# A change to a kernel

A Trainium2 kernel in raw Bass. Each change is traced through the code before it is run; then its result is given, and at the end why.

## The inputs

From the reference program:

~~~python
kernel_name = 'mk_macaron_d4_jaxref_r8_8adc66'
~~~

The reference program's inputs, by name, type and shape:

~~~text
L0_attn_x: float32 [4, 512, 128]
L0_attn_w_qkv: float32 [384, 128]
L0_attn_w_out: float32 [128, 128]
L0_attn_rel_emb: float32 [129, 8]
L0_ffn_input_patterns: float32 [1024, 128]
L0_ffn_process_input_weights: float32 [512, 1024]
L0_ffn_process_values: float32 [512, 64]
L0_ffn_output_input_weights: float32 [1024, 64]
L0_ffn_output_patterns: float32 [1024, 128]
L1_attn_Wq: float32 [128, 128]
L1_attn_Wk: float32 [128, 128]
L1_attn_Wv: float32 [128, 128]
L1_attn_Wo: float32 [128, 128]
L1_attn_Wb: float32 [128, 16]
L1_attn_bb: float32 [16]
L1_ffn_in_proj_w: float32 [384, 128]
L1_ffn_in_proj_b: float32 [384]
L1_ffn_out_proj_w: float32 [128, 128]
L1_ffn_out_proj_b: float32 [128]
L1_ffn_gate_w: float32 [8, 128]
L1_ffn_gate_b: float32 [8]
L1_ffn_expert_w: float32 [8, 128, 128]
L1_ffn_expert_b: float32 [8, 128]
L1_ffn_ln1_w: float32 [128]
L1_ffn_ln1_b: float32 [128]
L1_ffn_ln2_w: float32 [128]
L1_ffn_ln2_b: float32 [128]
L2_attn_Wqkv: float32 [384, 128]
L2_attn_Wout: float32 [128, 128]
L2_ffn_router_w: float32 [128, 8]
L2_ffn_router_b: float32 [8]
L2_ffn_w1: float32 [8, 128, 1024]
L2_ffn_b1: float32 [8, 1024]
L2_ffn_w2: float32 [8, 512, 128]
L2_ffn_b2: float32 [8, 128]
L3_attn_Wq: float32 [128, 128]
L3_attn_bq: float32 [128]
L3_attn_Wk: float32 [128, 128]
L3_attn_bk: float32 [128]
L3_attn_Wv: float32 [128, 128]
L3_attn_bv: float32 [128]
L3_attn_Wo: float32 [128, 128]
L3_attn_bo: float32 [128]
L3_ffn_wqkv: float32 [2, 128, 1536]
L3_ffn_q_scale: float32 [2, 64]
L3_ffn_k_scale: float32 [2, 64]
L3_ffn_wo: float32 [2, 512, 128]
L3_ffn_ln_g: float32 [2, 128]
L3_ffn_ln_b: float32 [2, 128]
L3_ffn_w1: float32 [2, 128, 682]
L3_ffn_b1: float32 [2, 682]
L3_ffn_w2: float32 [2, 341, 128]
L3_ffn_b2: float32 [2, 128]
~~~

## The kernel

This version passes the check below. Parts that the changes do not touch are left out, as marked.

~~~python
from contextlib import ExitStack, contextmanager
import numpy as np
import concourse.bass as bass
from concourse import mybir
F32 = mybir.dt.float32
BF16 = mybir.dt.bfloat16
I32 = mybir.dt.int32
ALU = mybir.AluOpType
ACT = mybir.ActivationFunctionType
AX = mybir.AxisListType
P = 128
B, L, D = 4, 512, 128
NT = L // P
# ... lines 14 to 19 left out
DEPTH, LH, LHD, WIN = 2, 8, 64, 64
# ... lines 21 to 23 left out
REL = 32
MAX_REL = 64
RW = 256
# ... lines 27 to 33 left out
LEVELS = [
    [("ident", P), ("tri", P), ("causalT", P), ("blockdiag", P), ("tri8", NE * NE), ("rope_cos", NT * 4),
     ("rope_sin", NT * 4), ("neg_half", NT), ("half", NT * 32), ("ones", P),
# ... lines 37 to 63 left out
    def up(self, by=1):
# ... lines 65 to 97 left out
        self.note, self.filled, self.taken = notes, notes("filled"), notes("taken")
# ... lines 99 to 106 left out
    after, parts = stream
# ... lines 108 to 181 left out
def normalize(nc, m, lane, src, dst, ready=None, gain=None, shift=None, out_T=None, col_gain=None, col_shift=None):
# ... lines 183 to 185 left out
    def vector(dve):
# ... lines 187 to 190 left out
        for t in range(NT):
            nc.vector.bn_stats(w.st6[:, t, :], src[:, t, :]).then_inc(norm_step, 1)
# ... lines 193 to 204 left out
        for t in range(NT):
            ins = nc.vector.tensor_scalar(dst[:, t, :], src[:, t, :], w.mv[:, t, 0:1], w.rstd[:, t:t + 1],
# ... lines 207 to 211 left out
        if gain is not None:
            yield 4.5
            dve.wait_ge(norm_step, n.up(NT))
            nc.vector.tensor_tensor(dst, dst, gain.unsqueeze(1).to_broadcast([P, NT, D]), ALU.mult).then_inc(norm_step, 1)
            yield 5.5
            dve.wait_ge(norm_step, n.up())
            nc.vector.tensor_tensor(dst, dst, shift.unsqueeze(1).to_broadcast([P, NT, D]),
# ... lines 219 to 223 left out
    def tensor(pe):
# ... lines 225 to 227 left out
        for t in range(NT):
            pe.wait_ge(norm_ready, NT if gain is not None else t + 1)
            ins = nc.tensor.transpose(lane.at[:, t * P:(t + 1) * P], dst[:, t, :], m.weight["ident"])
# ... lines 231 to 244 left out
def turn_tok(nc, m, lane, src, out_T, ready):
    f = lane.fills(1)
    def tensor(pe):
# ... lines 248 to 251 left out
        for t in range(NT):
            ins = nc.tensor.transpose(lane.at[:, t * P:(t + 1) * P], src[:, t, :], m.weight["ident"])
# ... lines 254 to 259 left out
def project_heads(nc, m, lane, a, srcs, row, q_dst, k_dst, V, q_scale):
# ... lines 261 to 273 left out
    def scalar(act):
        for t in range(NT):
# ... lines 276 to 281 left out
            nc.scalar.copy(v_heads(V)[:, t, :, 0:HD],
                           lane.at[:, 2 * D:3 * D].rearrange("p (h e) -> p h e", h=H)).then_inc(lane.taken, 1)
    def gpsimd(pool):
        yield 0.0
        free(pool)
        nc.gpsimd.memset(v_heads(V)[:, :, :, HD:HD + 1], 1.0)
        nc.gpsimd.memset(V[:, :, 9 * H:VW], 0.0)
# ... lines 289 to 346 left out
def half_rows(a, h):
    rows = slice(64 * (h % 2), 64 * (h % 2) + 64)
    return a.QK[rows, h // 2, 0:L], a.QK[rows, h // 2, L:2 * L]
def copy_q(copy, a, pair, src):
    for e in range(2):
        ins = copy(a.QX[64 * e:64 * e + 64, q_slot(2 * pair + e), :], src[64 * e:64 * e + 64, :])
# ... lines 353 to 364 left out
def turn_stacks(nc, m, lane, a, stkk, ready, cleared=None, once=False, on_vector=(1, 3, 5, 7)):
    f = lane.fills(8)
    def tensor(pe):
        for pair in range(8):
# ... lines 369 to 373 left out
            for side, stk in enumerate((a.stkq, stkk)):
                for t in range(NT):
                    ins = nc.tensor.transpose(lane.atb[:, side * L + t * P:side * L + (t + 1) * P],
                                              pair_of(stk, t, pair), m.identb)
            ins.then_inc(lane.filled, 1)
    def take(eng, copy, pair):
# ... lines 380 to 385 left out
        copy_q(copy, a, pair, lane.atb[:, 0:L])
        copy(a.KX[:, pair, :], lane.atb[:, L:2 * L]).then_inc(lane.taken, 1)
# ... lines 388 to 470 left out
def out_project(nc, m, lane, ot, oT, weight, row, dst, add, ready):
# ... lines 472 to 492 left out
    def vector(dve):
        yield 4.0
        dve.wait_ge(lane.filled, f + 2)
        nc.vector.tensor_tensor(dst.rearrange("p t d -> p (t d)"), lane.at, add.rearrange("p t d -> p (t d)"),
# ... lines 497 to 562 left out
class Ranks:
# ... lines 564 to 586 left out
    def pick(self, dve, k, vals, dst):
        dve.wait_ge(self.counted, self.chunks)
        return self.nc.vector.scalar_tensor_tensor(out=dst, in0=self.out[:, 0:self.chunks], scalar=float(k + 1), in1=vals,
                                                   op0=ALU.is_lt, op1=ALU.mult)
CI, CP = NI // P, NP_ // P
def l0_ffn_pre(nc, m, lane, a, b, l):
# ... lines 593 to 596 left out
    N = len(banks)
# ... lines 598 to 618 left out
    def scalar(act):
        for i in range(CI + 2):
            yield T * i + 1.0 + (1.0 if i >= CI else 0.0)
            act.wait_ge(lane.filled, f + i + 1)
            if i < CI:
                if i >= 2:
                    act.wait_ge(lane.taken, f + i - 1)
                nc.scalar.activation(w.row[:, (i % 2) * L:(i % 2 + 1) * L], at[i], ACT.Gelu,
                                     accum_out=w.acc[:, i:i + 1]).then_inc(lane.taken, 1)
            else:
                nc.scalar.copy(w.row[:, (i - CI) * L:(i - CI + 1) * L], at[i]).then_inc(lane.taken, 1)
# ... lines 630 to 640 left out
def l0_ffn_core(nc, m, note, a, b, l, before):
# ... lines 642 to 683 left out
    def scalar(act):
        yield 10.7
        act.wait_ge(row_in, 1)
        nc.scalar.activation(w.row, bank(m, 0), ACT.Gelu, scale=1.0 / L).then_inc(row, 1)
# ... lines 688 to 723 left out
def l0_ffn_post(nc, m, lane, a, b, l):
# ... lines 725 to 745 left out
    def scalar(act):
        for i in range(2):
            yield 3.0 * i + 1.7
            act.wait_ge(lane.filled, f + i + 1)
            nc.scalar.copy(w.row[:, i * L:(i + 1) * L], lane.at).then_inc(lane.taken, 1)
# ... lines 751 to 765 left out
def attend8(nc, m, note, a, kind, before):
    GROUPS = H // 4
    if kind == FULL:
        first = [[(2 * c + e, qt, 0, L)] for c in range(2) for qt in range(NT) for e in range(2)]
        second = [[(j, kt, 0, L)] for kt in range(NT) for j in range(4)]
    elif kind == CAUSAL:
# ... lines 772 to 775 left out
        second = [[(j, kt, kt * P, L)] for kt in range(2) for j in range(4)]
        second += [[(j, 2, 2 * P, L) for j in (2 * c, 2 * c + 1)] for c in range(2)]
        second += [[(j, 3, 3 * P, L) for j in range(4)]]
# ... lines 779 to 786 left out
    SCORES, RING, OUT = (0, 1), (2, 3, 4), 5
    NS, NR = len(SCORES), len(RING)
# ... lines 789 to 791 left out
    prob8 = m.core[:, 0:PROBS * L].rearrange("p (s n) -> p s n", s=PROBS)
# ... lines 793 to 814 left out
    def tensor(pe):
# ... lines 816 to 872 left out
        def weigh(f):
# ... lines 874 to 879 left out
            for kt in kinds[u]:
                for i in range(g * N2, (g + 1) * N2):
                    for n, (h, own, s, z) in enumerate(second_unit(i)):
# ... lines 883 to 885 left out
                        ins = nc.tensor.matmul(m.ps[32 * j:32 * j + 32, OUT, s:z], a.V[:, kt, 9 * h:9 * h + 32],
# ... lines 887 to 914 left out
    def vector(dve):
        for i in range(total1):
# ... lines 917 to 921 left out
            src = m.ps[:, SCORES[i % NS], 0:len(unit) * unit[0][3]]
            if len(unit) > 1:
                src = src.rearrange("p (a b) -> p a b", a=len(unit))
            nc.vector.tensor_reduce(nm_of(unit), src, AX.X, ALU.max, negate=True).then_inc(negmax, 1)
# ... lines 926 to 941 left out
    def scalar(act):
        def take_q(g, n):
            at = turn_at(g, n)
            act.wait_ge(ring_in, at + 1)
            if kind != FULL:
                copy_q(nc.scalar.copy, a, 2 * g + n, m.psb[:, RING[at % NR], 0:L]).then_inc(ring_out, 1)
            else:
                nc.scalar.copy(a.QK[:, 2 * g + n, 0:L], m.psb[:, RING[at % NR], 0:L]).then_inc(ring_out, 1)
# ... lines 950 to 965 left out
            if i == 0:
                left(act, "probabilities")
            if i >= PROBS:
                act.wait_ge(av, done_by(i - PROBS))
            nc.scalar.activation(prob8[:, i % PROBS, 0:w], m.ps[:, RING[at % NR], 0:w], ACT.Exp).then_inc(ring_out, 1)
            if i >= N2 + 3 and (i - 3) % N2 == 0:
                give_out((i - 3) // N2 - 1)
        yield LEAD + total2 + 0.5
        for g in range(max(0, (total2 - 4) // N2), GROUPS):
            give_out(g)
    def done(eng):
        eng.wait_ge(o_out, GROUPS)
    def maxima_out(eng):
        eng.wait_ge(negmax, total1)
    def maxima_split(eng):
        eng.wait_ge(max_split, GROUPS)
    def ring_empty(eng):
        eng.wait_ge(ring_out, total2 + 2 * GROUPS)
    def weighed_all(eng):
        eng.wait_ge(av, GROUPS * NW)
    leaves = Left("attend8", done, **{"score banks": maxima_out, "maxima": maxima_split, "ring": ring_empty,
                                      "probabilities": weighed_all})
    return [(LEAD + total2 + 1.0, dict(tensor=tensor, vector=vector, gpsimd=gpsimd, scalar=scalar))], done, leaves
def l0_attn_pre(nc, m, lane, a, b, l):
    s = m.pre
    normalize(nc, m, lane, m.x[b], s.h, out_T=s.hT)
    raw = s.raw.rearrange("p t (s n) -> p t s n", s=2)
    ready = project_heads(nc, m, lane, a, [(s.hT, m.weight["l0_qkv"], 0, 3 * D)], None, raw[:, :, 0], raw[:, :, 1], a.V,
                          -HD ** -0.5)
    stacked = stack_parts(nc, m, lane, a, s.raw_heads, a.stkq, s.stkk, s.res, ready)
    stacks_turned = turn_stacks(nc, m, lane, a, s.stkk, stacked)
    f = lane.fills(4)
    stored, moved, none_set = lane.note("stored"), lane.note("moved"), lane.note("none_set")
    shear = m.shear[a.p]
    def tensor(pe):
        for r in range(4):
            yield 3.0 * r
            pe.wait_ge(lane.taken, f + r)
            for i in range(4):
                for qt in range(NT):
                    h = 2 * (4 * (r % 2) + i) + r // 2
                    at = (NT * i + qt) * REL
                    ins = nc.tensor.matmul(lane.at[:, at:at + REL], a.QX[:, q_slot(h), qt * P:(qt + 1) * P],
                                           m.EX, start=True, stop=True)
            ins.then_inc(lane.filled, 1)
    def scalar(act):
        for r in range(4):
            yield 3.0 * r + 2.0
            act.wait_ge(lane.filled, f + r + 1)
            nc.scalar.copy(s.rel[:, r, :], lane.at).then_inc(lane.taken, 1)
    def vector(dve):
        yield 0.0
        dve.wait_ge(*stacks_turned)
        nc.vector.memset(a.Vs[0:32, 0, :], 0.0).then_inc(none_set, 1)
    def sync(sp):
        yield 0.1
        sp.wait_ge(*stacks_turned)
        sp.dma_start(a.Vs[32:128, :, :], a.V[0:96, :, :]).then_inc(moved, 16)
        sp.dma_start(a.Vs[0:32, 1:NT, :], a.V[96:128, 0:NT - 1, :]).then_inc(moved, 16)
        n = NT * 4
        for r in range(4):
            yield 3.0 * r + 3.0
            if r == 0 and b < 2:
                sp.wait_ge(m.shear_set[a.p], 16 * m.shear_parts)
            sp.wait_ge(lane.taken, f + r + 1)
            base = RW + r * n * P * RW
            dst = shear[base:base + n * P * RW].rearrange("(h i w) -> i h w", h=n, w=RW)[:, :, 0:REL]
            sp.dma_start(dst, s.rel[:, r, :].rearrange("p (h r) -> p h r", h=n)).then_inc(stored, 16)
    lane.add(14.0, tensor=tensor, scalar=scalar, sync=sync, vector=vector)
    def done(eng):
        eng.wait_ge(stored, 16 * 4)
        eng.wait_ge(moved, 16 * 2)
        eng.wait_ge(none_set, 1)
    return done
def l0_attn_core(nc, m, note, a, b, l, before):
    units = [(g, half) for g in range(4) for half in range(2)]
    U = len(units)
    BQ, BK = 32, 64
    NPR, NTS, NREL = 3, 3, 2
    TURN, WEIGH = 2, 3
    S, PT, O = (0, 1), (2, 3), (4, 5)
    scores, added, least, shifted, exps, turned, pT_ready, av, o_out = (note(n) for n in (
        "scores", "added", "least", "shifted", "exps", "turned", "pT_ready", "av", "o_out"))
    rel_in = [note(f"rel{i}") for i in range(NREL)]
# ... lines 1050 to 1060 stand in the diff
        return m.nm[:, 8 * i:8 * i + 8]
    def sync(sp):
        for g in range(4):
# ... lines 1064 to 1078 stand in the diff
            out = bank(m, S[i % 2])
            if i >= 2:
                pe.wait_ge(added, i - 1)
            if half == 0:
                nc.tensor.matmul(out[:, 0:BK], m.identb, m.far, start=True, stop=True)
            for n, at, _, _ in blocks(half):
                for j in range(4):
                    q, k = score_rows(a, 4 * g + j)
                    keys = (k[:, 0:BQ].unsqueeze(1).to_broadcast([P, 2, BQ]) if n == 0 else
                            k[:, BQ * (n - 1):BQ * (n + 1)])
                    ins = nc.tensor.matmul(out[BQ * j:BQ * (j + 1), at:at + BK], q[:, BQ * n:BQ * (n + 1)], keys,
                                           start=n > 0, stop=True, skip_group_check=True)
            ins.then_inc(scores, 1)
        def turn(u):
            pe.wait_ge(exps, u + 1)
            if u >= 2:
                pe.wait_ge(pT_ready, u - 1)
            for r in range(4):
                ins = nc.tensor.transpose(m.ps[:, PT[u % 2], r * P:(r + 1) * P], prob[:, u % NPR, r * P:(r + 1) * P],
                                          m.weight["ident"])
            ins.then_inc(turned, 1)
        def weigh(u):
            g, half = units[u]
            pe.wait_ge(pT_ready, u + 1)
            if half == 0 and g >= 1:
                pe.wait_ge(o_out, g)
            for n, at, v, row in blocks(half):
                for j in range(4):
                    h = 4 * g + j
                    col = at // P * P + BQ * j
                    to = BQ * (n // 4 * 2 + n % 2)
                    ins = nc.tensor.matmul(m.ps[BQ * j:BQ * (j + 1), O[row // BK], to:to + BQ], v[row:row + BK, 9 * h:9 * h + 32],
                                           pT[row:row + BK, u % NTS, col:col + BQ], start=True, stop=True)
            ins.then_inc(av, 1)
        for i in range(U + WEIGH):
            if i < U:
                yield i
                score(i)
            if TURN <= i < U + TURN:
                yield i + 0.3
                turn(i - TURN)
            if i >= WEIGH:
                yield i + 0.6
                weigh(i - WEIGH)
    def vector(dve):
        for i in range(U):
            g, half = units[i]
# ... lines 1126 to 1133 stand in the diff
            yield i + 0.7
            dve.wait_ge(added, i + 1)
            nc.vector.tensor_reduce(lows(i), eight(p), AX.X, ALU.min).then_inc(least, 1)
            yield i + 1.0
            dve.wait_ge(least, i + 1)
            nc.vector.tensor_tensor(eight(p), eight(p), lows(i).unsqueeze(2).to_broadcast([P, 8, BK]),
                                    ALU.subtract).then_inc(shifted, 1)
    def scalar(act):
        for i in range(U + WEIGH + 1):
            if i < U:
                yield i + 1.4
                act.wait_ge(shifted, i + 1)
                nc.scalar.activation(prob[:, i % NPR, :], prob[:, i % NPR, :], ACT.Exp, scale=-1.0).then_inc(exps, 1)
            if TURN <= i < U + TURN:
                yield i + 1.6
                u = i - TURN
                act.wait_ge(turned, u + 1)
                if u >= NTS:
                    act.wait_ge(av, u - NTS + 1)
                nc.scalar.copy(pT[:, u % NTS, :], bank(m, PT[u % 2])).then_inc(pT_ready, 1)
            if i >= WEIGH and (i - WEIGH) < U and units[i - WEIGH][1] == 1:
                yield i + 1.8
                g = units[i - WEIGH][0]
                act.wait_ge(av, i - WEIGH + 1)
                if g == 0:
                    before.read(act)
                own = a.otok[:, g, :].rearrange("p (t r n) -> p r t n", r=2, n=BK)
                out = m.ps[:, O[0]:O[1] + 1, 0:L // 2].rearrange("p r (t n) -> p r t n", n=BK)
                nc.scalar.copy(own, out).then_inc(o_out, 1)
    def done(eng):
        eng.wait_ge(o_out, 4)
    return [(U + WEIGH + 2.0, dict(tensor=tensor, scalar=scalar, vector=vector, sync=sync))], done, Left("l0_attn", done)
def l0_attn_post(nc, m, lane, a, b, l):
    divided = divide(nc, m, lane, a.otok, m.post.ot)
    out_project(nc, m, lane, m.post.ot, m.post.oT, m.weight["l0_out"], None, m.x[b], m.x[b], divided)
    lane.read = divided
    return lane.done
def l1_ffn_pre(nc, m, lane, a, b, l):
    s = m.pre
    y = m.y[b]
    cleared = clear_q(nc, m, lane, a)
    norm_ready = normalize(nc, m, lane, m.x[b], y)
    tmp = [s.tmp[:, i, 0:NT * H * 4].rearrange("p (t h e) -> p t h e", t=NT, e=4) for i in range(4)]
    roped = rope_heads(nc, m, lane, heads8(y), heads8(s.h), tmp, H, True, (norm_ready, NT))
    turn_tok(nc, m, lane, y, s.hT2, (norm_ready, NT))
    turn_tok(nc, m, lane, s.h, s.hT, roped)
    qkv = m.weight["l1f_qkv"]
    raw = s.raw.rearrange("p t (s n) -> p t s n", s=2)
    ready = project_heads(nc, m, lane, a, [(s.hT, qkv, 0, 2 * D), (s.hT2, qkv, 2 * D, 3 * D)], "l1f_qkv_b",
                          raw[:, :, 0], raw[:, :, 1], a.V, HD ** -0.5)
    stacked = stack_parts(nc, m, lane, a, s.raw_heads, a.stkq, s.stkk, s.res, ready)
    turn_stacks(nc, m, lane, a, s.stkk, stacked, cleared, on_vector=() if l == 1 and b >= 2 else (1, 3, 5, 7))
    return lane.done
def l1_ffn_core(nc, m, note, a, b, l, before):
    return attend8(nc, m, note, a, CAUSAL, before)
def l1_ffn_post(nc, m, lane, a, b, l):
    s = m.post
    y = m.y[b]
    divided = divide(nc, m, lane, a.otok, s.ot)
    lane.read = divided
    added = out_project(nc, m, lane, s.ot, s.oT, m.weight["l1f_out"], "l1f_out_b", y, y, divided)
    norm_ready = normalize(nc, m, lane, y, y, ready=added, gain=m.weight["l1f_ln1_w"], shift=m.weight["l1f_ln1_b"], out_T=s.hT)
    chosen = gates(nc, m, lane, s.hT, m.weight["l1f_gate"], "l1f_gate_b", 2, True, s.sel)
    HW = NE * D // 2
    f = lane.fills(2 * NT)
    summed = lane.note("summed")
    def tensor(pe):
        for u in range(2 * NT):
            yield 2.7 * u
            t, e0 = divmod(u, 2)
            pe.wait_ge(lane.taken, f + u)
            nc.tensor.matmul(lane.at, s.hT[:, t * P:(t + 1) * P], m.weight["l1f_exp"][:, e0 * HW:(e0 + 1) * HW],
                             start=True, stop=False)
            add_row(nc, m, lane.at, "l1f_exp_b", e0 * HW, (e0 + 1) * HW).then_inc(lane.filled, 1)
    def vector(dve):
        dve_at = Count()
        for u in range(2 * NT):
            yield 2.7 * u + 1.2
            t, e0 = divmod(u, 2)
            if u == 0:
# ... lines 1214 to 1243 left out
def l1_attn_pre(nc, m, lane, a, b, l):
# ... lines 1245 to 1266 left out
    def gpsimd(pool):
        yield 0.0
        free(pool)
        nc.gpsimd.memset(v_heads(a.V)[:, :, :, HD:HD + 1], 1.0)
        nc.gpsimd.memset(a.V[:, :, 9 * H:VW], 0.0).then_inc(zeroed, 1)
    def vector(dve):
# ... lines 1273 to 1279 left out
        nc.vector.tensor_tensor(v_heads(a.V)[:, :, :, 0:HD], v.rearrange("p t (h e) -> p t h e", e=HD),
# ... lines 1281 to 1319 left out
def l1_attn_core(nc, m, note, a, b, l, before):
# ... lines 1321 to 1326 left out
    prob = m.core[:, 2048:2048 + 2 * L].rearrange("p (s n) -> p s n", s=2)
    def tensor(pe):
        yield 0.0
        for t in range(NT - 1):
            ins = nc.tensor.matmul(m.ps[:, 5, t * 9 * H:(t + 1) * 9 * H], a.kraw[:, t, :], a.V[:, t, 0:9 * H],
                                   start=True, stop=True)
        ins.then_inc(states, 1)
        for i in range(U + 1):
# ... lines 1335 to 1344 left out
            if i >= 1:
# ... lines 1346 to 1355 left out
                for n, j in enumerate(order):
                    h = 4 * g + j
                    ins = nc.tensor.matmul(out[32 * j:32 * j + 32], a.V[:, t, 9 * h:9 * h + 32],
# ... lines 1359 to 1398 left out
def l2_ffn_pre(nc, m, lane, a, b, l):
# ... lines 1400 to 1461 left out
    def gpsimd(pool):
        yield 6.0
        pool.wait_ge(placed, 1)
        for t in range(NT):
            nc.gpsimd.indirect_dma_start(m.sorted_in[:, :], bass.IndirectOffsetOnAxis(ap=m.row_of[b][:, t:t + 1], axis=0),
# ... lines 1467 to 1486 left out
def l2_ffn_core(nc, m, note, a, b, l, before):
    LAG = 1
    acts = m.core[:, 0:2 * L].rearrange("p (s c t) -> p s c t", s=2, c=NC2)
    sigs = m.core[:, 2 * L:4 * L].rearrange("p (s c t) -> p s c t", s=2, c=NC2)
    ys = m.core[:, 4 * L:4 * L + TILES * D].rearrange("p (t d) -> p t d", t=TILES)
# ... lines 1492 to 1504 left out
    def sync(sp):
        def load(i):
# ... lines 1507 to 1513 left out
            sp.dma_start(m.ring[i % PLACES], m.experts[bass.ds(row, P), :]).then_inc(expert_in[i % PLACES], 16)
# ... lines 1515 to 1600 left out
def l2_ffn_post(nc, m, lane, a, b, l):
    s = m.post
    back, all_back = m.back, m.backs.up(16 * NT)
    def gpsimd(pool):
        yield 0.0
        for t in range(NT):
            nc.gpsimd.indirect_dma_start(s.h[:, t, :], None, m.sorted_out[b % 2][:, :],
                                         bass.IndirectOffsetOnAxis(ap=m.row_of[b][:, t:t + 1], axis=0)).then_inc(back, 16)
# ... lines 1609 to 1619 left out
def rope_attn_pre(nc, m, lane, a, b, weight, row, interleaved, once):
# ... lines 1621 to 1623 left out
    ready = project_heads(nc, m, lane, a, [(s.hT, weight, 0, 3 * D)], row, s.qk[:, :, 0:D], s.qk[:, :, D:2 * D], a.V,
# ... lines 1625 to 1648 left out
def l3_layer_pre(nc, m, lane, a, b, l):
# ... lines 1650 to 1652 left out
    half = D // 2
# ... lines 1654 to 1657 left out
    N = len(banks)
# ... lines 1659 to 1666 left out
    def turn_act(act):
        yield 1.5
        act.wait_ge(lane.filled, f0 + 1)
        nc.scalar.copy(s.hT[0:half, :], lane.at[0:half, :])
        nc.scalar.copy(s.hT[half:D, 1:L], lane.at[half:D, 0:L - 1]).then_inc(lane.taken, 1)
    def turn_dve(dve):
        yield 0.0
        nc.vector.memset(s.hT[half:D, 0:1], 0.0).then_inc(first_set, 1)
# ... lines 1675 to 1722 left out
    def scalar(act):
        for t in range(NT + 1):
# ... lines 1725 to 1728 left out
            if t < NT:
                for i in range(3):
                    yield T * t + 1.7 * i + 0.8
                    act.wait_ge(lane.filled, fill_of(t, i) + 1)
                    src = banks[fill_of(t, i) % N]
                    if i == 2:
                        if t == 0:
                            free(act)
                        nc.scalar.copy(a.V3[:, t, :], src).then_inc(lane.taken, 1)
                    else:
# ... lines 1739 to 1741 left out
                        nc.scalar.copy(s.raw3[:, t % 2, i * INNER:(i + 1) * INNER], src).then_inc(copied, 1)
                        if i == 0 and t >= 1:
                            act.wait_ge(summed, t)
                        nc.scalar.activation(s.sq[:, i * INNER:(i + 1) * INNER], src, ACT.Square).then_inc(lane.taken, 1)
# ... lines 1746 to 1748 left out
    def take_turn(act, t, i):
        act.wait_ge(lane.filled, fill_of(t, i) + 1)
        src = banks[fill_of(t, i) % N].rearrange("p (c q) -> p c q", c=4)
        nc.scalar.copy((a.Q3 if i == 3 else a.K3)[:, :, t * P:(t + 1) * P], src).then_inc(lane.taken, 1)
# ... lines 1753 to 1757 left out
    def gpsimd(pool):
        for t in range(NT):
# ... lines 1760 to 1771 left out
            nc.gpsimd.tensor_tensor(m.ss[:, 1, 0:2 * LH], m.ss[:, 0, 0:2 * LH], m.weight["half"][:, 0:2 * LH],
# ... lines 1773 to 1806 left out
def l3_layer_core(nc, m, note, a, b, l, before):
    BL = L // WIN
    units = [(c, half) for c in range(4) for half in range(2)]
# ... lines 1810 to 1816 left out
    prob = m.core[:, 0:NP3 * L].rearrange("p (s n) -> p s n", s=NP3)
    pT = m.core[:, NP3 * L:(NP3 + NT3) * L].rearrange("p (s n) -> p s n", s=NT3)
    def blocks(ap):
        return ap.rearrange("p (n k) -> p n k", n=4)
# ... lines 1821 to 1825 left out
    def tensor(pe):
        for i in range(U + WEIGH):
            yield i
            if i < U:
                c, half = units[i]
# ... lines 1831 to 1836 left out
                if half == 0:
                    nc.tensor.matmul(out[:, 0:P], m.identb, m.negfirst, start=True, stop=True)
                    nc.tensor.matmul(blocks(out)[:, 1:4, :], m.identb, m.negwin.unsqueeze(1).to_broadcast([P, 3, P]),
# ... lines 1840 to 1842 left out
                for r in range(4):
                    n = 4 * half + r
# ... lines 1845 to 1861 left out
            if i >= WEIGH:
                u = i - WEIGH
                c, half = units[u]
# ... lines 1865 to 1868 left out
                if half == 0 and c >= 1:
                    pe.wait_ge(o_out, c)
                for r in range(4):
                    n = 4 * half + r
# ... lines 1873 to 1897 left out
    def vector(dve):
        for i in range(U + WEIGH):
            yield i + 0.3
            if i < U:
                dve.wait_ge(scores, i + 1)
                nc.vector.tensor_reduce(m.nm[:, 4 * i:4 * i + 4], blocks(bank(m, S[i % 2])), AX.X, ALU.max,
                                        negate=True).then_inc(negmax, 1)
            if 1 <= i <= U:
# ... lines 1906 to 1909 left out
                p = blocks(prob[:, u % NP3, :])
                nc.vector.tensor_tensor(p, p, m.rsum[:, 4 * u:4 * u + 4].unsqueeze(2).to_broadcast([P, 4, P]),
                                        ALU.mult).then_inc(scaled, 1)
            if i >= WEIGH:
                u = i - WEIGH
                c, half = units[u]
                if half == 1:
# ... lines 1917 to 1934 left out
def l3_layer_post(nc, m, lane, a, b, l):
    s = m.post
    y = m.y[b]
    half = D // 2
    lane.read = added = project_turned(nc, m, lane, a.otok, m.weight["l3f_wo"][:, l * 4 * D:(l + 1) * 4 * D], y)
    moved, first_set, copied = lane.note("moved"), lane.note("first_set"), lane.note("half_copied")
    def shift_sync(sp):
        yield 0.0
        sp.wait_ge(*added)
        sp.dma_start(s.h[1:113, :, half:D], y[0:112, :, half:D]).then_inc(moved, 16)
        sp.dma_start(s.h[113:P, :, half:D], y[112:P - 1, :, half:D]).then_inc(moved, 16)
        sp.dma_start(s.h[0:1, 1:NT, half:D], y[P - 1:P, 0:NT - 1, half:D]).then_inc(moved, 16)
    def shift_dve(dve):
        yield 0.5
        nc.vector.memset(s.h[0:1, 0, half:D], 0.0).then_inc(first_set, 1)
        dve.wait_ge(*added)
        nc.vector.tensor_copy(s.h[:, :, 0:half], y[:, :, 0:half]).then_inc(copied, 1)
# ... lines 1952 to 2276 left out
def macaron(nc, packs, experts, stream, rel_emb, rows, masks, rope3, qk_scale, x_in, out):
    ctx = ExitStack()
    with ctx:
# ... lines 2280 to 2282 left out
        m.ps = ctx.enter_context(nc.psum_tensor("ps", [P, 8, 512], F32))
# ... lines 2284 to 2289 left out
        for p in range(2):
# ... lines 2291 to 2294 left out
            a.QX, a.KX = (whole[:, s:z].bitcast(BF16).rearrange("p (h n) -> p h n", n=L) for s, z in ((0, 4096), (4096, 6144)))
            v = 6144
            a.QK = whole[:, 0:4096].bitcast(BF16).rearrange("p (c n) -> p c n", c=8)
            a.V = whole[:, v:v + NT * VW].rearrange("p (t n) -> p t n", t=NT)
# ... lines 2299 to 2306 left out
            a.Vs = whole[:, s:s + NT * VW].rearrange("p (t n) -> p t n", t=NT)
            a.otok2 = sb(f"otok{p}", 4 * L)
# ... lines 2309 to 2332 left out
        s.tmp = s.rel = pre[:, 4096:6144].rearrange("p (i n) -> p i n", i=4)
# ... lines 2334 to 2392 left out
        m.shear = [nc.dram_tensor(f"shear{p}", [nrows * RW], F32).ap() for p in range(2)]
# ... lines 2394 to 2399 left out
        m.shear_set = [ctx.enter_context(nc.semaphore(f"shear{p}_set")) for p in range(2)]
# ... lines 2401 to 2412 left out
        with nc.Block() as block:
# ... lines 2414 to 2434 left out
            def _(dve):
# ... lines 2436 to 2441 left out
                for i, dst in enumerate((m.identb, m.negcausal, m.negblock, m.negwin, m.negfirst)):
                    nc.vector.tensor_copy(dst[:, :], mk[:, i * P:(i + 1) * P])
        nc.clear_and_free_semaphores(notes.made)
        nc.all_engine_barrier(sem_only=True)
        def fill_shear(p):
            def sync(sp):
                body = m.shear[p][0:(nrows - 2) * RW].rearrange("(a p w) -> p a w", p=P, w=2 * RW)
# ... lines 2449 to 2451 left out
                sp.dma_start(m.shear[p][(nrows - 2) * RW:nrows * RW].rearrange("(p w) -> p w", p=1),
# ... lines 2453 to 2488 left out
        def make_tables(notes):
# ... lines 2490 to 2494 left out
            def vector(dve):
# ... lines 2496 to 2498 left out
                for part, blocks in enumerate(((0, 2, 4), (1, 3), (5,))):
                    yield 0.05 + 0.05 * part
                    for base in (0, 64):
                        for i in blocks:
# ... lines 2503 to 2505 left out
                    if part < 2:
                        nc.vector.tensor_tensor(emb[part + 1], emb[part], est[:, HD * blocks[0]:HD * (blocks[0] + 1)],
# ... lines 2508 to 2614 left out
        slots, before = [], Ends()
# ... lines 2616 to 2641 left out
def shape_constants():
    i = np.arange(P)
    f = np.float32
    c = {"ident": np.eye(P, dtype=f), "tri": (i[None, :] < i[:, None]).astype(f),
         "causalT": (i[:, None] <= i[None, :]).astype(f), "blockdiag": (i[:, None] // HD == i[None, :] // HD).astype(f),
         "tri8": np.broadcast_to(np.tril(np.ones((NE, NE), f), -1).reshape(1, -1), (P, NE * NE)),
         "neg_half": np.full((P, NT), -0.5, f), "half": np.full((P, NT * 32), 0.5, f), "ones": np.ones((P, P), f),
         "fills": np.broadcast_to(P * np.arange(NT, dtype=f), (P, NT)),
         "tiles": np.broadcast_to(np.arange(TILES, dtype=f), (P, TILES))}
    pos = np.arange(L, dtype=f)
# ... lines 2652 to 2662 left out
    half = np.arange(0, LHD, 2, dtype=f)
    inv = (f(1.0) / f(10000.0) ** (half / f(LHD))).astype(f)
    ang = (pos[:, None] * inv[None, :]).astype(f).astype(np.float64)
    base = ((half + f(0.4 * LHD)) / f(1.4 * LHD)).astype(f)
    power = ((pos - L // 2) / f(WIN // 2)).astype(f)
# ... lines 2668 to 2730 left out
def kernel(**inputs):
# ... lines 2732 to 2743 left out
    out = nc.dram_tensor("out_0", (B, L, D), F32, kind="ExternalOutput").ap()
# ... lines 2745 to 2748 left out
~~~

## The check

Each version is built for the chip and then run in the instruction-level simulator with its race detector on. The run must end, and the outputs must be finite and agree with the reference within bounds. A version can fail by a data race, a semaphore race, a deadlock, NaN or inf, wrong values, a read of memory that it has not written, or a refusal by the build. The simulator fills memory that was never written with NaN and refuses most reads of bytes that still belong to an earlier tile.

## Change 1, to the kernel above

~~~diff
--- before.py
+++ after.py
@@ -1050,11 +1050,10 @@
     prob = m.core[:, 0:NPR * L].rearrange("p (s n) -> p s n", s=NPR)
     pT = m.core[:, NPR * L:(NPR + NTS) * L].rearrange("p (s n) -> p s n", s=NTS)
     rel = m.core[:, (NPR + NTS) * L:(NPR + NTS) * L + NREL * 2 * L].rearrange("p (g n) -> p g n", g=NREL)
-    def blocks(half):
-        for t in (2 * half, 2 * half + 1):
-            for odd in range(2):
-                for r in range(2):
-                    yield 4 * t + 2 * r + odd, (t % 2) * 256 + odd * 128 + r * 64, (a.V if odd else a.Vs)[:, t, :], 64 * r
+    def blocks(odd):
+        for t in range(NT):
+            for r in range(2):
+                yield 4 * t + 2 * r + odd, t * P + r * BK, (a.V if odd else a.Vs)[:, t, :], BK * r
     def eight(ap):
         return ap.rearrange("p (n k) -> p n k", n=8)
     def lows(i):
@@ -1064,15 +1063,14 @@
             yield max(0.0, 2.0 * (g - NREL + 1) + 0.6)
             if g >= NREL:
                 sp.wait_ge(added, 2 * (g - NREL + 1))
-            for j in range(4):
-                h = 4 * g + j
-                for odd in range(2):
-                    dst = rel[BQ * j:BQ * (j + 1), g % NREL, :].rearrange("p (t o r k) -> p t o r k", t=NT, o=2, r=2)
-                    for r in range(2):
-                        src = bass.AP(tensor=m.shear[a.p].tensor,
-                                      offset=RW + ((h % 2) * 8 + h // 2) * NT * P * RW + (BQ * odd + BK * r) * RW - 1,
-                                      ap=[[RW - 1, BQ], [P * RW, NT], [1, BK]])
-                        sp.dma_start(dst[:, :, odd, r], src).then_inc(rel_in[g % NREL], 16)
+            for odd in range(2):
+                for j in range(4):
+                    h = 4 * g + j
+                    dst = rel[BQ * j:BQ * (j + 1), g % NREL, odd * L:(odd + 1) * L]
+                    src = bass.AP(tensor=m.shear[a.p].tensor,
+                                  offset=RW + ((h % 2) * 8 + h // 2) * NT * P * RW + BQ * odd * RW - 1,
+                                  ap=[[RW - 1, BQ], [BK * RW, 2 * NT], [1, BK]])
+                    sp.dma_start(dst, src).then_inc(rel_in[g % NREL], 16)
     def tensor(pe):
         def score(i):
             g, half = units[i]
@@ -1126,8 +1124,7 @@
             p = prob[:, i % NPR, :]
             yield i + 0.4
             dve.wait_ge(scores, i + 1)
-            if half == 0:
-                dve.wait_ge(rel_in[g % NREL], 16 * 16 * (g // NREL + 1))
+            dve.wait_ge(rel_in[g % NREL], 16 * (8 * (g // NREL) + 4 * (half + 1)))
             if i >= NPR:
                 dve.wait_ge(turned, i - NPR + 1)
             nc.vector.tensor_tensor(p, bank(m, S[i % 2]), rel[:, g % NREL, half * L:(half + 1) * L], ALU.add).then_inc(added, 1)
~~~

### Trace

1. The diff, in order.
   - `blocks(half)` becomes `blocks(odd)`. A unit now covers all four `t` with one parity of 32-row query block. This touches the columns of `prob`/`pT` and of PSUM banks 0 and 1, and the choice of `a.V` or `a.Vs`.
   - `sync`: 16 DMAs per group of shape [32, 4, 64] become 8 of [32, 8, 64]. They run with `odd` outermost and write `rel[..., odd*L:(odd+1)*L]`. All still increment `rel_in[g % NREL]` by 16.
   - `vector`: the wait on `rel_in` was once per group, at the full count. It now comes in each half, at `16 * (8 * (g // NREL) + 4 * (half + 1))`.

2. Does the new enumeration cover the same blocks? With `odd=0`, n = 0, 2, 4, 6, 8, 10, 12, 14 at columns 0, 64, ..., 448. With `odd=1`, n = 1, 3, ..., 15 at the same columns. All 16 blocks appear once, and each unit fills exactly 512 fp32, one bank. Coverage is complete.

3. Is the far mask still joined to block 0? The `far` matmul writes `out[:, 0:BK]` with `start=True`, only in half 0. The first yield is n=0, at=0, and its four matmuls have `start=False`. They go to quadrants j=0..3, where the bits of columns 0..63 are set by `far`. The next block, n=2, uses `start=True` and clears each quadrant's bits only after block 0 has added there. The Trainium skill's PSUM page says the clear touches bits and not data, so the finished sums survive. Half 1 holds no n=0, so no accumulation lacks a seed.

4. Do the values meet the right rows in `weigh`? For n=6: t=1, r=1, at=192, row=64, and `col = 192 // 128 * 128 + 32*j = 128 + 32j`. The transpose of columns 128..255 puts prob columns 192..255 on partitions 64..127, which match `pT[64:128, ...]`. Keys for n=6 are 32*5 .. 32*7 = 160..223. `Vs` is V moved down by 32 tokens (the moves in `l0_attn_pre`), so `Vs[64:128, 1]` holds tokens 160..223. For the last block, n=15: t=3, row=64, keys 448..511, and `V[64:128, 3]` holds them. The values agree.

5. Are the output columns right? `to = BQ * (n // 4 * 2 + n % 2)`: n=0 gives 0, n=1 gives 32, n=6 gives 64, n=15 gives 7*32 = 224. The bank is `O[row // BK]`. Even units fill columns 0, 64, 128, 192 and odd units 32, 96, 160, 224 in both banks. ScalarE reads 0..255 of both banks only after `av` of the second unit. The wait on `o_out` still precedes the first unit of the next group, so no column is overwritten before that copy.

6. Does `rel` get the same bytes? The old source offset was 32*odd*RW + 64*r*RW + 128*t*RW. The new middle dimension has step 64*RW and count 8, so index i=2t+r gives the same offset. The destination column i*64 equals the new `at`. The destination view is 32 x 512 and the source 32 x 8 x 64, each 16384 elements. Whether the builder demands equal ranks is not printed, and the Trainium skill does not say. Nothing shown establishes a refusal.

7. Slot reuse: is a `rel` slot overwritten early? For g=2, `sp` waits `added >= 2*(2-2+1) = 2`, so both units of g=0 have read slot 0. For g=3, `added >= 4` covers g=1. This closes the overwrite question. It also means all earlier DMAs on that slot's semaphore have finished, because unit 1 of the old group waited for the full 128.

8. Semaphore values, g=0, slot 0. `sp` issues eight DMAs with no wait among them: odd=0, j=0..3, then odd=1, j=0..3. Unit 0 waits for 16*(0+4) = 64. Unit 1 waits for 128. For g=2 the values are 16*(8+4) = 192 and 256; g=1 and g=3 repeat them on slot 1. The totals are reachable, so nothing hangs.

9. Which increments can make 64? Both views have 32 as their slowest dimension, so each DMA spreads over k=16 engines and each engine posts +1 when its own share lands. At most 8*16 = 128 increments are in flight on one semaphore. Say 15 engines finish their shares of all four even DMAs (60), and four of those engines finish their share of the first odd DMA (4). The count is 64, while the sixteenth engine still owes its rows of every even DMA. The DMA page of the Trainium skill warns of exactly this: two DMAs in flight sharing one semaphore let a later one's early completions fill the count, and one queue gives no completion order across engines.

10. Does another wait hide it? In the loop, before `nc.vector.tensor_tensor(p, bank(m, S[0]), rel[:, 0, 0:L], ALU.add)` of unit 0, stand `scores >= 1`, which comes from TensorE and says nothing of these DMAs, and this `rel_in` wait. `sp` issues the odd=1 DMAs behind no wait on `least`, `added` or any other consumer. The `added` gate sits only at the head of a group. The old wait, 16*16*(g//NREL+1), was the full sum of everything outstanding, so no other increment could stand in for it. The 64 and 192 waits lack that property.

11. The half-1 waits, 128 and 256, are full sums and are sound. The two fault sites per slot are the half-0 waits, and the unordered read behind each is of `rel[..., 0:L]`.

12. Weighing: the block order, PSUM bits, V rows and `rel` bytes all agree, so values would be right whenever the data has landed. The fault is that the half-0 wait can be met by increments of the odd=1 DMAs instead of the odd=0 ones. It exists for every group, from the first unit on. The forecast is that the race detector reports this ambiguous wait as a semaphore race, with a data race on `rel` as its consequence. The remaining doubt is whether the detector treats DMAs of one queue as completing in order.

Verdict before the run: it fails with a semaphore race (chance of passing: 21 in 100).

### Result

The version failed with a semaphore race.

~~~text
SemaphoreRace: DVE (I-23913) waits for semaphore $160 set1_9 >= 64, which can be met by SP (I-42882) (incremented it to 16), SP (I-42883) (incremented it to 32), SP (I-42884) (incremented it to 48), SP (I-42885) (incremented it to 64) and also by SP (I-42886) (incremented it to 80), SP (I-42887) (incremented it to 96), SP (I-42888) (incremented it to 112), SP (I-42889) (incremented it to 128): on hardware the wait may pass after either.
~~~

## Trying a fix

Steps 8 to 10 found it: DVE waits for `set1_9` at 64; the even-row DMAs I-42882 to I-42885 and the odd-row ones I-42886 to I-42889 can both supply it. A repair can order odd increments after even ones; an SP wait does so without new semaphores.

~~~diff
--- before.py
+++ after.py
@@ -1065,4 +1065,6 @@
                 sp.wait_ge(added, 2 * (g - NREL + 1))
             for odd in range(2):
+                if odd:
+                    sp.wait_ge(rel_in[g % NREL], 16 * (8 * (g // NREL) + 4))
                 for j in range(4):
                     h = 4 * g + j
~~~

SP now issues the odd-row DMAs only after the semaphore reached 64, or 192 on the slot's second use, so every odd increment follows the even ones that DVE counts. The new wait depends only on DMAs already issued, so it cannot deadlock. The next group's increments stay behind `added`, which follows both DVE waits. The remaining risk is a second fault hidden so far, such as wrong values or an ordering in left-out lines. Chance of passing: 88 in 100.

The patched version passed the check.

The run confirms that the ambiguous wait is gone and that the values stay right; the patched version was not run on a chip. The patch cures the fault but orders more than the data needs: the `odd=1` DMAs of a group no longer overlap its `odd=0` DMAs, and `sp` stands at the new wait meanwhile. The split of the half-0 and half-1 waits is kept. One sentence above needs a correction: what `added` holds back is the next group on the same slot, `g + 2`. Group `g + 1` counts on the other semaphore, and for `g=1` `sp` waits for no `added` at all.

## Why change 1 failed

The message names the two sets of DMAs that can meet the wait, and the DMA page gives the rule: each engine posts its own +1, so two DMAs in flight on one semaphore can fill the count before the earlier one has landed. The old half-0 wait, `16 * 16 * (g // NREL + 1)`, was the full sum of all issued so far on that semaphore, so no other DMA's increments could stand in for one that had not landed. A chip would be harmed too: by the DMA page, `rel[..., 0:L]` could be read with some rows stale; not run there.

The trace in hindsight. The forecast was right. Steps 8 to 10 decided it, and they hold. Step 12's doubt, whether the detector takes DMAs of one queue as completing in order, is settled by the message: it does not for this wait. Step 6's doubt about the [32, 512] destination against the [32, 8, 64] source is settled too, since the build went through and the patched version keeps both views. The data race on `rel` that step 12 foresaw as a consequence was not reported; likely the check stopped at the semaphore race.

To carry over. When one wait for all DMAs on a semaphore is split into earlier waits for part of them, check that each threshold equals everything that can have been issued on that semaphore by then; otherwise give each part its own semaphore, or issue the later part only behind a wait for the earlier one.
